# A change to a kernel

A Trainium2 kernel in raw Bass. Each change is traced through the code before it is run; then its result is given, and at the end why.

## The inputs

The reference program's inputs, by name, type and shape:

~~~text
L0_attn_x: float32 [16, 512, 256]
L0_attn_w_qkv: float32 [256, 3072]
L0_attn_w_out: float32 [1024, 256]
L0_attn_q_scale: float32 [64]
L0_attn_k_scale: float32 [64]
L0_ffn_weight_int8: int8 [256, 256]
L0_ffn_weight_scale: float32 [256, 1]
L0_ffn_bias: float32 [256]
L1_attn_wq: float32 [256, 16, 64]
L1_attn_bq: float32 [16, 64]
L1_attn_wk: float32 [256, 16, 64]
L1_attn_bk: float32 [16, 64]
L1_attn_wv: float32 [256, 16, 64]
L1_attn_bv: float32 [16, 64]
L1_attn_wo: float32 [16, 64, 256]
L1_attn_bo: float32 [256]
L1_ffn_fast_b: float32 [16, 16]
L1_ffn_w_fc: float32 [1024, 256]
L1_ffn_w_proj: float32 [256, 1024]
L1_ffn_u: float32 [1024, 16]
L1_ffn_v: float32 [16, 256]
L1_ffn_gate: float32 []
~~~

## The kernel

This version passes the check below. Parts that the changes do not touch are left out, as marked.

~~~python
import itertools
import math
from contextlib import ExitStack
import numpy as np
import concourse.bass as bass
from concourse import mybir
from concourse.alu_op_type import AluOpType as ALU
F32 = mybir.dt.float32
F32R = mybir.dt.float32r
BF16 = mybir.dt.bfloat16
INT8, INT32 = (mybir.dt.int8, mybir.dt.int32)
ACT = mybir.ActivationFunctionType
AX = mybir.AxisListType
P = 128
B, S, DIM = (16, 512, 256)
TT = S // P
DC = DIM // P
HEADS, DH = (16, 64)
PAIRS = HEADS // 2
PW = 2 * DH
WS = 128
NW = S // WS
HD = HEADS * DH
HC = HD // P
# ... lines 25 to 36 left out
def semaphores(nc, prefix, *names):
    return {name: nc.alloc_semaphore(f"{prefix}_{name}") for name in names}
# ... lines 39 to 79 left out
        e.tensor_tensor(self.shift[:, :], self.minus[:, :], self.rs[:, :], ALU.mult).then_inc(g['shift_pool'], 1)
    def apply(self, e, unit, rows, tiles=range(TT), done=True):
        g = self.sems
        e.wait_ge(g['shift_pool'], unit + 1)
        for t in tiles:
            last = e.activation(rows[:, t, :], rows[:, t, :], ACT.Identity, bias=self.shift[:, t:t + 1],
                scale=self.rs[:, t:t + 1])
        if done:
            last.then_inc(g['y_act'], 1)
def broadcast_rows(ap, n):
    return ap.rearrange('(a n) -> a n', a=1).to_broadcast([P, n])
def run_attention(nc, io, mem, psum):
# ... lines 92 to 98 stand in the diff
        'rot_pool', 'raw_dve', 'ss_dve', 'rl_act', 'rn_act', 'kn_pool', 'qt_pe', 'qt_dve', 'kt_pe', 'kt_act',
        'sc_pe', 'sm_dve', 'e_act', 'rc_dve', 'exn_pool', 't_pe', 'pt_act', 'pt_dve', 'pv_pe', 'ot_act', 'op_pe',
        'op_dve', 'y_out', 'w1_act', 'w1_pool', 'scale_in', 'trig_in', 'sc_dve', 'ident_in', 'wo_in', 'trig_dve', 'zero_pool',
        'mask_pool', 'wh_act', 'wl_pool', 'wl_dve')
    norm = Norm(nc, 'ln1', mem)
    whi, wlo, xhi, xlo = (mem['whi'], mem['wlo'], mem['xhi'], mem['xlo'])
    ident, wo, qT, kT, v, ot = (mem['ident'], mem['wo'], mem['qT'], mem['kT'], mem['v'], mem['ot'])
    sm, ex, pt, nm, rs, rc = (mem['sm'], mem['ex'], mem['pt'], mem['nm'], mem['rs'], mem['rc'])
    ra, rb, qr, sq, ss, rl, rn = (mem[k] for k in ('ra', 'rb', 'qr', 'sq', 'ss', 'rl', 'rn'))
    def span(w):
        lo, hi = (max(0, w - 1), min(NW - 1, w + 1))
        return lo, hi, (hi - lo + 1) * WS
    def rows(h):
        return slice(h * DH, (h + 1) * DH)
# ... lines 113 to 124 left out
    class Half:
        def __init__(self, b, p, u, first, last):
            self.b, self.p, self.u, self.first, self.last = (b, p, u, first, last)
            self.pair = PAIRS * b + p
            self.window, self.w = (NW * self.pair + 2 * u, 2 * u)
            self.next_window, self.next_w = (self.window + 2, 2 - 2 * u)
            self.next_par = (p + u) % 2
        def has_next(self):
            return not (self.last and (self.p, self.u) == (PAIRS - 1, 1))
        def has_pair(self, k):
            return not (self.last and self.p + k >= PAIRS or self.first and self.p + k < 0)
        def at(self, p, u):
            return (self.p, self.u) == (p, u)
    def run_halves(e, body):
        for b in range(B):
            for p in range(PAIRS):
# ... lines 141 to 144 left out
    w_raw = [mem['stage'][:, :], flat(mem['ot'])[:, 0:3 * HD]]
    def piece_columns(k):
        return slice(PIECES[k][0] * 3 * PW, (PIECES[k][-1] + 1) * 3 * PW)
    RAW_UNDER = {0: 3, 3: 4, 4: 5}
    x_first = [nc.alloc_semaphore(f'att_x_first{k}') for k in range(2)]
    def dma_piece(e, k, c):
        e.dma_start(w_raw[c][:, piece_columns(k)], io['wqkv0'][:, c, piece_columns(k)]).then_inc(w_in[k], 16)
    def act_weights_high(e, k):
        e.wait_ge(w_in[k], 16 * DC)
        for c in range(DC):
            e.activation(whi[:, c, piece_columns(k)], w_raw[c][:, piece_columns(k)],
                ACT.Copy).then_inc(g['wh_act'], 1)
    def weights_low(e, k, c, event):
        e.wait_ge(g['wh_act'], DC * k + c + 1)
        e.tensor_tensor(wlo[:, c, piece_columns(k)], w_raw[c][:, piece_columns(k)],
            whi[:, c, piece_columns(k)].bitcast(F32), ALU.subtract).then_inc(g[event], 1)
    def pool_weights_low(e, k):
        weights_low(e, k, 0, 'wl_pool')
# ... lines 163 to 178 left out
    def dve_tables(e):
        e.wait_ge(g['scale_in'], 32)
        e.wait_ge(g['trig_in'], 16)
        scales = mem['scales'][:, :, :].rearrange('p k d -> p (k d)').unsqueeze(1).to_broadcast([P, TT, 2 * DH])
        for j in range(2):
            last = e.tensor_tensor(pair_tables(mem['rot'], j), pair_tables(mem['trig'], j), scales, ALU.mult)
        last.then_inc(g['trig_dve'], 1)
        e.wait_ge(g['trig_dve'], 1)
    def pair_tables(t, j):
        return t[:, :, 2 * j:2 * j + 2, :].rearrange('p t k d -> p t (k d)')
    def rotary(t, j):
        return mem['rot'][:, t, 2 * j:2 * j + 2, :].unsqueeze(2).to_broadcast([P, 2, 2, DH])
    w1_in = [nc.alloc_semaphore(f'att_w1_in{k}') for k in range(2)]
    W1_FIRST, W1_COUNT = (8, 2 * DC * 2)
    w1_hi, w1_lo = (mem[k][:, :, :, :].rearrange('p w c n -> p (w c n)') for k in ('w1_hi', 'w1_lo'))
    w1_raw = [flat(mem['xin'])[:, k * 512:(k + 1) * 512] for k in range(2)]
    def w1_columns(k):
        return slice(k * 512, (k + 1) * 512)
# ... lines 197 to 228 stand in the diff
            last.then_inc(g['pj_pe'], 1)
    def pe_q_transpose(e, n, m, par):
        e.wait_ge(g['rot_pool'], TT * m + TT)
        if due(n):
            e.wait_ge(g['ot_act'], n)
        for t in range(TT):
            last = e.transpose(QK[:, t * P:(t + 1) * P], qr[par][:, t, 0:PW], ident[:, :])
        last.then_inc(g['qt_pe'], 1)
    def pe_k_transpose(e, m, par):
        e.wait_ge(g['qt_dve'], m + 1)
        e.wait_ge(g['kn_pool'], m + 1)
        for t in range(TT):
            last = e.transpose(QK[:, t * P:(t + 1) * P], qr[par][:, t, PW:2 * PW], ident[:, :])
        last.then_inc(g['kt_pe'], 1)
    def pe_scores(e, i, m, par, w):
# ... lines 244 to 247 left out
        for j in range(2):
# ... lines 249 to 253 left out
            for h in range(2):
                for a in range(2):
                    first, wide = (a * DH, width - DH) if lo < w + j < hi else (0, width)
                    queries = (w + j) * WS + a * DH
                    last = e.matmul(SC[j][h][a * DH:(a + 1) * DH, first:first + wide],
                        qT[par][rows(h), queries:queries + DH],
                        kT[par][rows(h), lo * WS + first:lo * WS + first + wide], start=True, stop=True)
                last.then_inc(g['sc_pe'], 1)
    def pe_transpose_weights(e, i, w, h, follows):
        lo, hi, width = span(w)
        e.wait_ge(g['exn_pool'], 2 * i + h + 1)
        if due(i) and not (h and spare(i)):
            e.wait_ge(g['pt_dve' if h else 'pt_act'], i)
        if h and spare(i):
# ... lines 268 to 275 stand in the diff
            last = e.transpose(tp_bank(h, i)[:, k * P:(k + 1) * P], ex[h][w][:, k * P:(k + 1) * P], ident[:, :])
        last.then_inc(g['t_pe'], 1)
    def pe_values(e, n, p):
        for k in range(NW):
            lo, hi, width = span(k)
            if k in (0, 2):
                e.wait_ge(g['pt_act'], NW * n + NW - 1 + k // 2)
                e.wait_ge(g['pt_dve'], NW * n + (NW if k or spare(NW * n + NW - 1) else NW - 1))
            for h in range(2):
                last = e.matmul(QK[rows(h), lo * WS:(hi + 1) * WS], v[p % 4][:, k, rows(h)], pt_keys(h, k),
                    start=k == 0, stop=k == NW - 1, skip_group_check=True)
        last.then_inc(g['pv_pe'], 1)
    def pe_out_project(e, seq, k):
        if k:
            e.wait_ge(g['op_dve'], 2 * seq + 1)
        elif seq == 0:
            e.wait_ge(g['wo_in'], 16)
        for t in range(2):
            for c in range(HC):
                last = e.matmul(QK[:, t * DIM:(t + 1) * DIM], ot[:, c, (2 * k + t) * P:(2 * k + t + 1) * P],
                    wo[:, c, :], start=c == 0, stop=c == HC - 1)
        last.then_inc(g['op_pe'], 1)
    def pe_half(e, at):
        n, p, u, i, w = (at.pair, at.p, at.u, at.window, at.w)
        seq, pair = (at.b + (p + 2) // PAIRS, (p + 2) % PAIRS)
# ... lines 301 to 318 stand in the diff
            pe_transpose_weights(e, i, w, 0, at.has_next())
            if at.has_pair(2):
                pe_project(e, seq, n + 2, pair, w, 0)
                pe_project(e, seq, n + 2, pair, w, 1)
            pe_transpose_weights(e, i, w, 1, at.has_next())
# ... lines 324 to 340 stand in the diff
                pe_project(e, seq, n + 2, pair, w + 1, 1)
        else:
            pe_transpose_weights(e, i, w, 0, at.has_next())
            if at.has_pair(2):
                pe_project(e, seq, n + 2, pair, w, 0)
                pe_project(e, seq, n + 2, pair, w, 1)
            pe_transpose_weights(e, i, w, 1, at.has_next())
            if at.at(0, 1) and not at.first:
                pe_out_project(e, at.b - 1, 1)
            pe_transpose_weights(e, i + 1, w + 1, 0, at.has_next())
            if at.has_pair(2) and p == 0:
                pe_project(e, seq, n + 2, pair, w + 1, 0)
            pe_transpose_weights(e, i + 1, w + 1, 1, at.has_next())
            if at.has_pair(2) and p:
                pe_project(e, seq, n + 2, pair, w + 1, 0)
            if at.has_pair(2):
# ... lines 357 to 366 stand in the diff
        e.activation(sq[:, t, :], PJ[t % 2][:, 0:2 * PW], ACT.Square).then_inc(g['sq_act'], 1)
    def act_norms(e, m, par):
        e.wait_ge(g['ss_dve'], m + 1)
        e.activation(rl[:, :], ss[:, 1, :], ACT.Ln).then_inc(g['rl_act'], 1)
        e.wait_ge(g['rl_act'], m + 1)
        e.activation(rn[:, par, :], rl[:, :], ACT.Exp, scale=-0.5).then_inc(g['rn_act'], 1)
    def act_k_evacuate(e, m, par):
        e.wait_ge(g['kt_pe'], m + 1)
        e.activation(kT[par][:, :], QK[:, :], ACT.Copy).then_inc(g['kt_act'], 1)
    def act_exp(e, i, w, h):
        lo, hi, width = span(w)
        e.wait_ge(g['sm_dve'], 2 * i + h + 1)
        e.activation(ex[h][w][:, 0:width], sm[h][w % 2][:, 0:width], ACT.Exp, bias=nm[:, w, h:h + 1], scale=-1.0,
            accum_out=rs[:, w, h:h + 1]).then_inc(g['e_act'], 1)
    def act_evacuate_weights(e, i, w):
        lo, hi, width = span(w)
        e.wait_ge(g['t_pe'], 2 * i + 1)
        e.activation(pt_window(0, w), blocks(TP, w), ACT.Copy).then_inc(g['pt_act'], 1)
    def act_o_evacuate(e, n, p):
# ... lines 386 to 388 left out
        e.activation(ot[:, p, :], QK[:, :], ACT.Copy).then_inc(g['ot_act'], 1)
    def act_next_weights(e, k):
        e.wait_ge(w1_in[k % 2], 16 * (k // 2 + 1))
        e.activation(w1_hi[:, w1_columns(k)], w1_raw[k % 2], ACT.Copy).then_inc(g['w1_act'], 1)
    def act_half(e, at):
        n, p, u, i, w = (at.pair, at.p, at.u, at.window, at.w)
        ahead, next_i, next_w = (at.has_next(), at.next_window, at.next_w)
        if u == 0:
            if at.has_pair(1):
                act_project(e, n + 1, (p + 1) % PAIRS, 3)
            if i and spare(i - 1):
                act_exp(e, i + 1, w + 1, 1)
            if at.has_pair(-1):
                act_o_evacuate(e, n - 1, (p - 1) % PAIRS)
            if at.has_pair(1):
# ... lines 404 to 410 left out
            if at.has_pair(2):
                act_project(e, n + 2, (p + 2) % PAIRS, w)
            if at.has_pair(1):
                act_k_evacuate(e, n + 1, (p + 1) % 2)
            act_evacuate_weights(e, i + 1, w + 1)
            if ahead:
                act_exp(e, next_i + 1, next_w + 1, 1)
        else:
            if at.has_pair(2):
                act_project(e, n + 2, (p + 2) % PAIRS, 1)
            if p in (3, 4) and not at.first:
                norm.apply(e, at.b - 1, mem['res'], (2 * p - 6,), False)
# ... lines 423 to 433 stand in the diff
                act_project(e, n + 2, (p + 2) % PAIRS, w)
            if ahead:
                act_exp(e, next_i, next_w, 1)
                act_exp(e, next_i + 1, next_w + 1, 0)
            act_evacuate_weights(e, i + 1, w + 1)
            if ahead and not spare(i + 1):
                act_exp(e, next_i + 1, next_w + 1, 1)
        if at.first and (at.at(0, 0) or at.at(2, 0)):
# ... lines 442 to 451 stand in the diff
            e.wait_ge(g['rot_pool'], TT * m + t - 1)
        heads = 'p (k h d) -> p k h d'
        qk = PJ[t % 2][:, 0:2 * PW].rearrange(heads, k=2, h=2)
        e.tensor_tensor(ra[:, t % 2, :].rearrange(heads, k=2, h=2), qk, rotary(t, 0), ALU.mult)
        last = e.tensor_tensor(rb[:, t % 2, :].rearrange(heads, k=2, h=2), qk, rotary(t, 1), ALU.mult)
        last.then_inc(g['rot_dve'], 1)
    def dve_norms(e, m):
        e.wait_ge(g['sq_act'], TT * m + TT)
        e.tensor_reduce(ss[:, 0, :], sq[:, :, :].rearrange('p t (h d) -> p (t h) d', d=DH), AX.X,
            ALU.add).then_inc(g['raw_dve'], 1)
        e.wait_ge(g['raw_dve'], m + 1)
        e.tensor_scalar(ss[:, 1, :], ss[:, 0, :], NORM_FLOOR ** 2, None, ALU.max).then_inc(g['ss_dve'], 1)
    def dve_q_evacuate(e, m, par):
        e.wait_ge(g['qt_pe'], m + 1)
        e.tensor_copy(qT[par][:, :], QK[:, :]).then_inc(g['qt_dve'], 1)
# ... lines 467 to 483 left out
    def dve_residual(e, seq, k):
# ... lines 485 to 489 left out
        e.tensor_tensor(halves(mem['res'], k), QK[:, :], halves(mem['xres'], k), ALU.add).then_inc(g['op_dve'], 1)
    def dve_stats(e, seq, k, close=True):
        e.wait_ge(g['op_dve'], 2 * seq + k + 1)
        norm.stats(e, seq, mem['res'], (2 * k, 2 * k + 1), close)
    def dve_amax(e, seq, t):
        if t == 0:
            e.wait_ge(norm.sems['y_act'], seq + 1)
        col = TT * seq + t
        e.tensor_reduce(mem['amax'][:, col:col + 1], mem['res'][:, t, :], AX.X, ALU.max, apply_absolute_value=True)
    def dve_half(e, at):
        n, p, u, i, w = (at.pair, at.p, at.u, at.window, at.w)
        ahead, next_i, next_w, par = (at.has_next(), at.next_window, at.next_w, at.next_par)
        out = at.at(0, 1) and not at.first
        if u == 0 and at.has_pair(1):
            dve_rotate(e, n + 1, 3)
        if u == 0 and i and spare(i - 1):
            dve_reciprocals(e, i + 1, w + 1)
        if u == 0 and at.has_pair(1):
            dve_norms(e, n + 1)
        if u == 1 and at.has_pair(2):
            dve_rotate(e, n + 2, 1)
# ... lines 511 to 521 stand in the diff
            dve_mask_max(e, next_i + 1, par, next_w + 1, 0)
        if out:
            dve_residual(e, at.b - 1, 0)
        dve_evacuate_weights(e, i, w)
        if ahead and u == 1 and spare(i + 1):
            dve_evacuate_weights(e, i + 1, w + 1)
            if at.has_pair(2):
                dve_rotate(e, n + 2, w)
            dve_mask_max(e, next_i + 1, par, next_w + 1, 1)
            dve_reciprocals(e, next_i, next_w)
        else:
            if ahead:
# ... lines 534 to 539 left out
            if u == 0 and at.has_pair(2):
# ... lines 541 to 543 left out
            if u == 1 and at.has_pair(2):
# ... lines 545 to 551 left out
        if not at.first:
            for t, step in enumerate(((5, 0), (6, 0), (7, 0), (7, 1))):
# ... lines 554 to 560 left out
    def pool_k_norm(e, m, par):
        e.wait_ge(g['rn_act'], m + 1)
        e.wait_ge(g['rot_pool'], TT * m + TT)
        keys = qr[par][:, :, PW:2 * PW].rearrange('p t (h d) -> p t h d', d=DH)
        factor = rn[:, par, :].rearrange('p (t h) -> p t h', t=TT)[:, :, 2:4]
        e.tensor_tensor(keys, keys, factor.unsqueeze(3).to_broadcast([P, TT, 2, DH]),
# ... lines 567 to 573 left out
    def pool_next_weights(e, k):
        e.wait_ge(g['w1_act'], k + 1)
        e.tensor_tensor(w1_lo[:, w1_columns(k)], w1_raw[k % 2], w1_hi[:, w1_columns(k)].bitcast(F32),
            ALU.subtract).then_inc(g['w1_pool'], 1)
    def pool_half(e, at):
        n, p, u, i, w = (at.pair, at.p, at.u, at.window, at.w)
        if u == 0 and at.has_pair(1):
            pool_rotate(e, n + 1, (p + 1) % 2, 3)
        if u == 0 and i and spare(i - 1):
            pool_softmax(e, i + 1, w + 1)
        if u == 0 and at.has_pair(1):
            pool_k_norm(e, n + 1, (p + 1) % 2)
        if u == 1 and at.has_pair(2):
# ... lines 587 to 589 left out
        if at.has_next() and u == 1 and spare(i + 1):
            if at.has_pair(2):
                pool_rotate(e, n + 2, p % 2, w)
            pool_softmax(e, at.next_window, at.next_w)
        else:
            if at.has_next():
                pool_softmax(e, at.next_window, at.next_w)
                pool_softmax(e, at.next_window + 1, at.next_w + 1)
            if at.has_pair(2):
                pool_rotate(e, n + 2, p % 2, w)
        if at.first and (at.at(0, 1) or at.at(2, 1)):
            pool_weights_low(e, 3 + p // 2)
        if w1_piece(at) is not None:
            pool_next_weights(e, w1_piece(at))
    x_tiles = io['x'].rearrange('(b t p) d -> b p t d', t=TT, p=P)
    y_tiles = io['y1'].rearrange('(b t p) d -> b p t d', t=TT, p=P)
    with nc.Block() as block:
# ... lines 607 to 613 stand in the diff
                e.dma_start(mem['xres'][:, :, :], x_tiles[seq]).then_inc(g['x_keep'], 16)
            def store(seq):
                e.wait_ge(norm.sems['y_act'], seq + 1)
                e.dma_start(y_tiles[seq + 1], mem['res'][:, :, :]).then_inc(g['y_out'], 16)
            for k in range(2):
                e.dma_start(mem['xin'][:, 2 * k:2 * k + 2, :], x_tiles[0][:, 2 * k:2 * k + 2]).then_inc(x_first[k],
                    16)
            for k in range(len(PIECES)):
                dma_piece(e, k, 0)
                if k == 0:
                    e.dma_start(mem['trig'], io['trig'].rearrange('(t p) k d -> p t k d',
                        p=P)).then_inc(g['trig_in'], 16)
            for signal in w_in:
                e.wait_ge(signal, 16 * DC)
            e.dma_start(mem['wo'][:, :, :], io['wo0'].rearrange('(c p) n -> p c n', p=P)).then_inc(g['wo_in'], 16)
            e.dma_start(mem['xres'][:, :, :], x_tiles[0]).then_inc(g['x_keep'], 16)
            load(1)
            for b in range(B - 2):
                load(b + 2)
# ... lines 633 to 639 stand in the diff
                    store(B - 2)
                if k >= 2:
                    e.wait_ge(g['w1_pool'], k - 1)
                e.dma_start(w1_raw[k % 2], raw[:, w1_columns(k)]).then_inc(w1_in[k % 2], 16)
            store(B - 1)
            e.wait_ge(g['y_out'], 16 * B)
            e.wait_ge(g['x_in'], 16 * (B - 1))
            for signal in w1_in:
                e.wait_ge(signal, 16 * (W1_COUNT // 2))
        @block.gpsimd
        def _(e):
            pool_mask(e)
# ... lines 652 to 659 left out
                pool_rotate(e, 1, 1, t)
            for w in range(2):
                pool_softmax(e, w, w)
            run_halves(e, pool_half)
            norm.rstd(e, B - 1)
        @block.scalar
        def _(e):
            e.dma_start(mem['ident'][:, :], io['ident']).then_inc(g['ident_in'], 16)
            dma_piece(e, 0, 1)
            for c, name in enumerate(('q_scale', 'k_scale')):
                e.dma_start(mem['scales'][:, c, :], broadcast_rows(io[name], DH)).then_inc(g['scale_in'], 16)
            e.preload_act_table_set('natural_log_exp_and_others')
# ... lines 672 to 678 stand in the diff
                if t == 1:
                    act_weights_high(e, 1)
            act_weights_high(e, 2)
            act_norms(e, 0, 0)
            for t in range(TT - 1):
                act_project(e, 1, 1, t)
            act_k_evacuate(e, 0, 0)
            for w in range(2):
                for h in range(2):
                    act_exp(e, w, w, h)
            run_halves(e, act_half)
            act_o_evacuate(e, B * PAIRS - 1, PAIRS - 1)
            norm.apply(e, B - 1, mem['res'])
        @block.vector
# ... lines 693 to 699 stand in the diff
                dve_rotate(e, 0, t)
                if t == 1:
                    dve_weights_low(e, 1)
            dve_norms(e, 0)
            for t in range(2):
                dve_rotate(e, 1, t)
            dve_q_evacuate(e, 0, 0)
            dve_weights_low(e, 2)
            dve_rotate(e, 1, 2)
            e.wait_ge(g['mask_pool'], 2)
            for w in range(2):
                for h in range(2):
                    dve_mask_max(e, w, 0, w, h)
            for w in range(2):
                dve_reciprocals(e, w, w)
            run_halves(e, dve_half)
            for k in range(2):
                dve_residual(e, B - 1, k)
                dve_stats(e, B - 1, k)
            for t in range(TT):
                dve_amax(e, B - 1, t)
# ... lines 721 to 727 stand in the diff
            pe_q_transpose(e, 0, 0, 0)
            for c in range(DC):
                pe_project(e, 0, 1, 1, 2, c)
            pe_k_transpose(e, 0, 0)
            for c in range(DC):
                pe_project(e, 0, 1, 1, 3, c)
            pe_scores(e, 0, 0, 0, 0)
            run_halves(e, pe_half)
            pe_values(e, B * PAIRS - 1, PAIRS - 1)
            e.wait_ge(g['ot_act'], B * PAIRS)
            for k in range(2):
                pe_out_project(e, B - 1, k)
# ... lines 740 to 752 stand in the diff
    mem['v'] = [sb(f'v{i}', [P, TT, PW]) for i in range(4)]
    mem['weights'] = sb('pt', [P, 2 * NW * 3 * WS])
    pt = mem['weights'][:, :].rearrange('p (h k n) -> p h k n', h=2, k=NW)
    mem['pt'] = [pt[:, h, :, :] for h in range(2)]
    for k, n in dict(sm=2, ex=4).items():
        mem[k] = [[sb(f'{k}{h}{i}', [P, 3 * WS]) for i in range(n)] for h in range(2)]
    mem.update(shared)
    mem['trig'] = flat(mem['res']).rearrange('p (t k d) -> p t k d', t=TT, k=4)
    return mem
def attention_psum(nc, stack):
    def ps(name):
        return stack.enter_context(nc.psum_tensor(name, [P, 512], F32))
# ... lines 765 to 767 left out
def run_layers(nc, io, mem, psum):
# ... lines 769 to 775 left out
    i = semaphores(nc, 'in', 'int8', 'rows', 'fc', 'bias', 'rank', 'proj', 'wo', 'wq')
# ... lines 777 to 780 left out
    ident, xs = (mem['ident'], mem['xs'])
# ... lines 782 to 785 left out
    def kv_unit(b, c):
        return (b + 1, c - 1) if c else (b, HC - 1)
    def at_unit(b, c):
        return (b, c - 1) if c else (b - 1, HC - 1)
    def out_unit(b, c):
        return (b, c - 2) if c >= 2 else (b - 1, HC - 2 + c)
# ... lines 792 to 805 left out
    def row_pair(name):
        return mem[name][:, :].unsqueeze(1).to_broadcast([P, 2, DIM])
# ... lines 808 to 819 left out
    def dve_begin(e):
        e.tensor_reduce(mem['top'][:, 0:1], mem['amax'][:, :], AX.X, ALU.max).then_inc(w['top_dve'], 1)
        e.tensor_copy(mem['ident16'][:, :], ident[:, :])
# ... lines 823 to 840 left out
    def dve_fc_scales(e):
# ... lines 842 to 846 left out
        dve_scales(e, FC, DIM)
# ... lines 848 to 852 left out
    def dve_fc_tern(e, h):
        for c in range(4):
            last = e.scalar_tensor_tensor(fc_tern[h][:, c, :], fc_rows[h][:, c, :],
                st[:, 2, 4 * h + c:4 * h + c + 1],
                fc_less[h][:, c, :], ALU.is_gt, ALU.subtract)
        link(e, last)
    def dve_fc_difference(e):
        for h in range(2):
            last = e.tensor_tensor(fc_less[h], fc_tern[h], fc_rows[h], ALU.subtract)
# ... lines 862 to 885 left out
    def dve_fc_low(e, c):
        for k in range(2):
            cols = slice(k * 512, (k + 1) * 512)
            e.wait_ge(w['fhi_act'], 2 * c + k + 1)
            last = e.tensor_tensor(mem['flo'][:, c, cols], fc_t[c][:, cols], mem['fhi'][:, c, cols].bitcast(F32),
                ALU.subtract)
# ... lines 892 to 904 left out
    def dve_proj_tern(e):
        for c in range(DC):
            last = e.scalar_tensor_tensor(proj_tern[c], proj_rows[c], st[:, 2, c:c + 1], proj_less[c], ALU.is_gt,
                ALU.subtract)
        last.then_inc(w['tern_dve'], 1)
        e.wait_ge(w['set_pool'], 1)
        for c in range(DC):
            last = e.tensor_scalar(mem['diag'][:, c * P:(c + 1) * P], ident[:, :], st[:, 1, c:c + 1], None,
# ... lines 913 to 942 left out
    def pe_begin(e):
        e.wait_ge(w['top_dve'], 1)
        e.transpose(T[:, 0:P], mem['top'][:, 0:1].to_broadcast([P, P]), ident[:, :]).then_inc(w['top_pe'], 1)
    def pe_fc_transpose(e, n):
# ... lines 947 to 950 left out
        for c in range(4):
            last = e.transpose(D[n % 2][:, c * P:(c + 1) * P], fc_tern[h][:, c, t * P:(t + 1) * P], ident[:, :])
# ... lines 953 to 966 left out
    def pe_proj_transpose(e, n):
# ... lines 968 to 972 left out
        for k, (t, c) in enumerate(itertools.product(range(2), range(2))):
            last = e.transpose(D[n % 2][:, k * P:(k + 1) * P], proj_tern[c][:, (2 * n + t) * P:(2 * n + t + 1) * P],
                ident[:, :])
        last.then_inc(w['tr_pe'], 1)
    def pe_proj_scales(e):
        e.wait_ge(w['tr_act'], 7)
        e.wait_ge(w['diag_dve'], 1)
        e.matmul(D[0][:, 0:DIM], mem['ones'], mem['diag'], start=True, stop=True).then_inc(w['psc_pe'], 1)
# ... lines 981 to 993 left out
    def act_fc_rows(e, n):
        t, h = divmod(n, 2)
        e.wait_ge(w['tr_pe'], n + 1)
        e.activation(fc_t[t][:, h * 512:(h + 1) * 512], D[n % 2][:, :], ACT.Copy).then_inc(w['tr_act'], 1)
    def act_fc_high(e, c):
        for k in range(2):
            e.wait_ge(w['lr_dve'], 2 * c + k + 1)
            cols = slice(k * 512, (k + 1) * 512)
            e.activation(mem['fhi'][:, c, cols], fc_t[c][:, cols], ACT.Copy).then_inc(w['fhi_act'], 1)
    def act_proj_rows(e, n):
        e.wait_ge(w['tr_pe'], 4 + n + 1)
        e.activation(halves(mem['proj_t'], n), D[n % 2][:, :], ACT.Copy).then_inc(w['tr_act'], 1)
# ... lines 1006 to 1008 left out
    def act_query_weights(e, c, cols):
        e.wait_ge(i['wq'], 32)
        e.activation(mem['wq_hi'][:, c, cols], mem['wq_raw'][c][:, cols], ACT.Copy).then_inc(w['wq_act'],
            1)
    def act_weights(e, b, c):
# ... lines 1014 to 1025 left out
        if (b, c) == (0, 7):
            e.wait_ge(w['psc_pe'], 1)
            e.activation(mem['psc'][:, :], D[0][:, 0:DIM], ACT.Copy).then_inc(w['tr_act'], 1)
    def pool_query_weights(e, c, cols, n):
        e.wait_ge(w['wq_act'], n)
        e.tensor_tensor(mem['wq_lo'][:, c, cols], mem['wq_raw'][c][:, cols], mem['wq_hi'][:, c, cols].bitcast(F32),
            ALU.subtract).then_inc(w['wq_pool'], 1)
# ... lines 1033 to 1038 left out
    def act_out_weights(e, n):
        e.wait_ge(i['wo'], 16)
        e.activation(out_columns('wo_hi', n), out_columns('wo_raw', n), ACT.Copy).then_inc(w['wo_act'], 1)
    def pool_out_weights(e, n):
        e.wait_ge(w['wo_act'], n + 1)
        e.tensor_tensor(out_columns('wo_lo', n), out_columns('wo_raw', n), out_columns('wo_hi', n).bitcast(F32),
            ALU.subtract).then_inc(w['wo_pool'], 1)
# ... lines 1046 to 1056 left out
    def pe_split_product(e, bank, hi, lo, xhi, xlo, col):
        parts = [(a, x, c) for c in range(DC) for a, x in ((hi, xhi), (hi, xlo), (lo, xhi))]
        for k, (a, x, c) in enumerate(parts):
            last = e.matmul(bank[:, :], a[:, c, col * P:(col + 1) * P], x[:, c, :], start=k == 0,
# ... lines 1061 to 1069 left out
    def pe_round_transpose(e, s):
# ... lines 1071 to 1073 left out
        for c in range(DC):
            last = pe_rows_transpose(e, T16[:, c * S:(c + 1) * S], mem['xi'], c, mem['ident16'][:, :])
        last.then_inc(g['xi_pe'], 1)
    def pe_int8(e, s, k):
# ... lines 1078 to 1083 left out
        for t in (2 * k, 2 * k + 1):
            for c in range(DC):
                last = e.matmul(T[:, t % 2 * DIM:(t % 2 + 1) * DIM], mem['xi_t'][:, c, t * P:(t + 1) * P],
                    mem['w8'][:, c, :], start=c == 0, stop=c == DC - 1)
        last.then_inc(g['f0_pe'], 1)
    def pe_y2(e, s, c):
# ... lines 1090 to 1095 left out
        pe_rows_transpose(e, T, y2_rows(s), c, ident[:, :]).then_inc(g['y2_pe'], 1)
    def y3_bank(c):
        return Q_BANK if c else T
    def pe_y3(e, s, c):
        if c:
            if inside(s + 1):
                e.wait_ge(g['qu_dve'], HC * (s + 1) + HC)
            else:
                e.wait_ge(g['y3l_dve'], 2 * s)
        else:
# ... lines 1106 to 1108 left out
            elif inside(s + 2):
# ... lines 1110 to 1112 left out
        pe_rows_transpose(e, y3_bank(c), y3_rows(s), c, ident[:, :]).then_inc(g['y3_pe'], 1)
    def pe_k(e, s, c):
        if c == 0:
            e.wait_ge(g['y2l_dve'], 2 * s + 2)
        if due(HC * s + c):
            e.wait_ge(g['ku_dve'], HC * s + c)
        pe_chunk(e, 'k', K_BANK, s, c).then_inc(g['k_pe'], 1)
    def pe_v(e, s, c):
        if inside(s - 3):
            e.wait_ge(g['sq_dve'], FC * (s - 3) + c + 1)
        elif due(HC * s + c):
            e.wait_ge(g['v_dve'], HC * s + c)
        pe_chunk(e, 'v', V_BANK, s, c).then_inc(g['v_pe'], 1)
    def pe_q(e, s, c):
        if (s, c) == (0, 0):
            e.wait_ge(w['wq_pool'], 4)
        if due(HC * s + c):
            e.wait_ge(g['qu_dve'], HC * s + c)
# ... lines 1131 to 1133 left out
    def pe_rows_product(e, banks, parts, c):
        for t in range(TT):
            bank = banks[t // 2]
            for k, (xt, weight) in enumerate(parts):
                last = e.matmul(bank[:, t % 2 * DIM:(t % 2 + 1) * DIM], xt[:, t * P:(t + 1) * P], weight[:, c, :],
                    start=c == 0 and t % 2 == 0 and k == 0, stop=c == HC - 1 and k == len(parts) - 1,
                    skip_group_check=True)
        return last
    def pe_out(e, s, c):
        e.wait_ge(g['al_pool'], HC * s + c + 1)
# ... lines 1144 to 1155 left out
    def pe_up(e, s, c):
# ... lines 1157 to 1160 left out
        if inside(kv_unit(s + 2, c)[0]):
            e.wait_ge(g['v_dve'], HC * (s + 3) + c)
        elif (s, c) == (B - 3, 1):
            e.wait_ge(g['ku_dve'], HC * B)
# ... lines 1165 to 1204 left out
    def act_high(e, pe, out, bank, dst, s, c):
        e.wait_ge(g[pe], 2 * s + c + 1)
        e.activation(dst[:, c, :], bank[:, :], ACT.Copy).then_inc(g[out], 1)
# ... lines 1208 to 1213 left out
    def act_round_transposed(e, s):
# ... lines 1215 to 1217 left out
        e.activation(flat(mem['xi_t']), T16, ACT.Copy).then_inc(g['xi_act'], 1)
# ... lines 1219 to 1222 left out
    def act_k(e, s, c):
        if (s, c) == (0, 0):
            e.wait_ge(w['ready_dve'], 2)
        e.wait_ge(g['k_pe'], HC * s + c + 1)
        act_negative_exp(e, K_BANK, mem['ek'], c, 'nbk', 'kr_act', 'ke_act', HC * s + c)
    def act_q(e, s, c):
        e.wait_ge(g['q_pe'], HC * s + c + 1)
        if (s, c) == (0, 0):
            e.wait_ge(w['wo_pool'], 4)
        act_negative_exp(e, Q_BANK, mem['eq'], c, 'nbq', 'qr_act', 'qe_act', HC * s + c)
    def act_q_inverse(e, s, c):
        n = HC * s + c
# ... lines 1235 to 1248 left out
    def act_square_high(e, s, c):
# ... lines 1250 to 1253 left out
        e.activation(mem['rhi'][c % 2], mem['sq'][c % 2], ACT.Copy).then_inc(g['rh_act'], 1)
# ... lines 1255 to 1275 left out
        kv, at, square = (kv_unit(b, c), at_unit(b, c), square_unit(b, c))
# ... lines 1277 to 1337 left out
    def dve_low(e, act, out, bank, dst, hi, s, c):
        e.wait_ge(g[act], 2 * s + c + 1)
        e.tensor_tensor(dst[:, c, :], bank[:, :], hi[:, c, :].bitcast(F32), ALU.subtract).then_inc(g[out], 1)
    def dve_k(e, s, c):
        e.wait_ge(g['ke_act'], HC * s + c + 1)
        if due(HC * s + c):
            e.wait_ge(g['v_dve'], HC * s + c)
# ... lines 1345 to 1347 left out
    def dve_v(e, s, c):
        e.wait_ge(g['ku_dve'], HC * s + c + 1)
        e.wait_ge(g['v_pe'], HC * s + c + 1)
        e.scalar_tensor_tensor(mem['uk'], mem['uk'], 1.0, V_BANK[:, :], ALU.mult, ALU.mult,
            accum_out=mem['kv'][:, c:c + 1]).then_inc(g['v_dve'], 1)
    def dve_sums(e, s):
        e.wait_ge(g['v_dve'], HC * s + HC)
# ... lines 1355 to 1363 left out
    def dve_at(e, s, c):
        n = HC * s + c
# ... lines 1366 to 1374 left out
        e.tensor_scalar(mem['at'], mem['z'], factor, term, ALU.mult, ALU.add).then_inc(g['at_dve'], 1)
    def dve_q(e, s, c):
        n = HC * s + c
# ... lines 1378 to 1391 left out
    def dve_out_bias(e, s, k):
        e.wait_ge(g['o_pe'], HC * s + HC)
# ... lines 1394 to 1438 left out
        kv, at = (kv_unit(b, c), at_unit(b, c))
# ... lines 1440 to 1498 left out
    def pool_bias(e, s):
# ... lines 1500 to 1503 left out
        e.tensor_tensor(mem['y1'][:, :, :], mem['y1'][:, :, :],
            mem['bias'][:, :].unsqueeze(1).to_broadcast([P, TT, DIM]), ALU.add).then_inc(g['yb_pool'], 1)
# ... lines 1506 to 1524 left out
    def pool_at_low(e, s, c):
        n = HC * s + c
# ... lines 1527 to 1529 left out
        e.tensor_tensor(mem['alo'][c % 2], mem['at'], mem['ahi'][c % 2].bitcast(F32),
            ALU.subtract).then_inc(g['al_pool'], 1)
    def pool_square_low(e, s, c):
# ... lines 1533 to 1536 left out
        e.tensor_tensor(mem['rlo'][c % 2], mem['sq'][c % 2], mem['rhi'][c % 2].bitcast(F32),
            ALU.subtract).then_inc(g['rl_pool'], 1)
# ... lines 1539 to 1548 left out
        square, at = (square_unit(b, c), at_unit(b, c))
# ... lines 1550 to 1583 left out
    def all_steps(e, step):
        for b in range(FIRST, LAST + 1):
            for c in range(HC):
# ... lines 1587 to 1589 left out
    with nc.Block() as block:
        @block.sync
        def _(e):
            e.dma_start(mem['y1'][:, :, :], y1[1]).then_inc(g['y_in'], 16)
            e.dma_start(mem['w8raw'][:, :, :], io['w8'].rearrange('(c p) n -> p c n', p=P)).then_inc(i['int8'], 16)
            for name in ('ws', 'bias'):
                e.dma_start(mem[name][:, :], broadcast_rows(io[name], DIM)).then_inc(i['rows'], 16)
# ... lines 1597 to 1627 left out
        def _(e):
            for dst, src in ((mem['bq'][:, :], io['bq']), (mem['bk'][:, :], io['bk']), (mem['bv'][:, :], io['bv']),
                (mem['bo'][:, :], broadcast_rows(io['bo'], DIM))):
# ... lines 1631 to 1634 left out
            e.dma_start(mem['wo_raw'], io['wo1'].rearrange('(c p) n -> p c n', p=P)).then_inc(i['wo'], 16)
# ... lines 1636 to 1645 left out
def layers_memory(nc, stack, shared):
    def sb(name, shape, dt=F32):
        return stack.enter_context(nc.sbuf_tensor('b_' + name, shape, dt))
    mem = {k: sb(k, v) for k, v in dict(ring=[P, 11, S], y1=[P, TT, DIM], qf=[P, TT, DIM], ws=[P,
        DIM], bo=[P, DIM], bias=[P, DIM], psc=[P, DIM], g1=[P, 2, S], g2=[P, 2, S], half=[P, TT],
        eps=[P, 1], ln_eps=[P, 1], unround=[P, 1], xs=[P, 2], top=[P, 2], gate=[P, 1], wst=[P, 4,
            FC], nbq=[P, HC],
        nbk=[P, HC], bq=[P, HC], bk=[P, HC], one_bq=[P, HC], one_bk=[P, HC], bv=[P, HC], su=[P, 2, HC], kv=[P, HC],
        kb=[P, HC], ki=[P, HC], cc=[P, 2, HC], nc=[P, 2, HC], **Norm.buffers('ln2'), **Norm.buffers('ln3'),
        **Norm.buffers('ln4')).items()}
    mem['wq_hi'], mem['wq_lo'] = (sb(k, [P, DC, HD], F32R) for k in ('wq_hi', 'wq_lo'))
    mem['fhi'], mem['flo'] = (sb(k, [P, DC, HID], F32R) for k in ('fhi', 'flo'))
    mem['proj_t'] = sb('proj_t', [P, FC, DIM], F32R)
    for k, n in dict(y2=4, y3=3).items():
        mem[k] = [sb(f'{k}_{i}', [P, TT, DIM]) for i in range(n)]
    for k in ('y2hi', 'y2lo'):
        mem[k] = [sb(f'{k}{i}', [P, DC, S], F32R) for i in range(2)]
    mem['y3hi'], mem['y3lo'] = (sb(k, [P, DC, S], F32R) for k in ('y3hi', 'y3lo'))
    for k in ('rhi', 'rlo', 'ahi', 'alo'):
        mem[k] = [sb(f'{k}{i}', [P, S], F32R)[:, :] for i in range(2)]
    mem['wo_hi'], mem['wo_lo'] = (sb(k, [P, HC, DIM], F32R) for k in ('wo_hi', 'wo_lo'))
    mem['w8raw'] = sb('w8raw', [P, DC, DIM // 4], INT32)
    mem['w8'], mem['ident16'] = (sb('w8', [P, DC, DIM], BF16), sb('ident16', [P, P], BF16))
    mem['xi'], mem['xi_t'] = (sb('xi', [P, TT, DIM], BF16), sb('xi_t', [P, DC, S], BF16))
    ring = mem['ring']
    for i, k in enumerate(('at', 'z', 'uq', 'eq', 'r')):
        mem[k] = ring[:, i, :]
# ... lines 1673 to 1679 left out
    for k, pair in dict(rows=first, less=second, tern=third).items():
        mem['fc_' + k] = [t.rearrange('p (c n) -> p c n', n=DIM) for t in pair]
# ... lines 1682 to 1689 left out
def layers_psum(nc, stack):
    def ps(name):
        return stack.enter_context(nc.psum_tensor(name, [P, 512], F32))
    return {'a': [ps(k) for k in ('k', 'v_up', 'q')], 'o': [ps('out0'), ps('out1')],
        'd': [ps('down0'), ps('down1')], 't': ps('t')}
def build(nc, io):
    with ExitStack() as both:
        shared = {k: both.enter_context(nc.sbuf_tensor('s_' + k, v, F32)) for k,
            v in dict(amax=[P, TT * B], ident=[P,
            P]).items()}
        for k in ('w1_hi', 'w1_lo'):
            shared[k] = both.enter_context(nc.sbuf_tensor('s_' + k, [P, 2, DC, HD], F32R))
        with ExitStack() as stack:
            mem, psum = (attention_memory(nc, stack, shared), attention_psum(nc, stack))
            run_attention(nc, io, mem, psum)
        with ExitStack() as stack:
            mem, psum = (layers_memory(nc, stack, shared), layers_psum(nc, stack))
            run_layers(nc, io, mem, psum)
def pair_columns(w):
    w = w.reshape(DC, P, 3, PAIRS, PW).transpose(1, 0, 3, 2, 4)
    return np.ascontiguousarray(w.reshape(P, DC, 3 * HD))
def rotary_tables():
    inv_freq = (1.0 / 10000.0 ** (np.arange(0, DH, 2, dtype=np.float32) / DH)).astype(np.float32)
    n = np.arange(S)[:, None]
    sign = np.where(np.arange(DH) < DH // 2, -1.0, 1.0)
# ... lines 1715 to 1719 left out
def chunk_columns(w):
    w = np.stack(w).reshape(3, DC, P, HD)
    return np.ascontiguousarray(w.transpose(2, 0, 1, 3).reshape(P, 3 * DC, HD))
def chunk_bias(v):
    return np.ascontiguousarray(v.reshape(HC, P).T)
def kernel(**inputs):
# ... lines 1726 to 1728 left out
    arrays = {'x': a['L0_attn_x'].reshape(B * S, DIM), 'wqkv0': pair_columns(a['L0_attn_w_qkv']),
        'wo0': a['L0_attn_w_out'], 'q_scale': a['L0_attn_q_scale'], 'k_scale': a['L0_attn_k_scale'],
        'trig': rotary_tables(), 'ident': np.eye(P, dtype=np.float32),
        'w8': np.ascontiguousarray(a['L0_ffn_weight_int8'].T).view(np.int32),
        'ws': a['L0_ffn_weight_scale'].reshape(DIM), 'bias': a['L0_ffn_bias'],
        'wqkv1': chunk_columns([a['L1_attn_wq'], a['L1_attn_wk'], a['L1_attn_wv']]),
        'bq': chunk_bias(a['L1_attn_bq']), 'bk': chunk_bias(a['L1_attn_bk']), 'bv': chunk_bias(a['L1_attn_bv']),
        'wo1': a['L1_attn_wo'].reshape(HD, DIM), 'bo': a['L1_attn_bo'], 'fast_b': a['L1_ffn_fast_b'],
# ... lines 1737 to 1741 left out
    io['y1'] = nc.dram_tensor('y1', ((B + 1) * S, DIM), F32, kind='Internal').ap()
    io['out'] = nc.dram_tensor('out', (B * S, DIM), F32, kind='ExternalOutput').ap()
    build(nc, io)
    result = run_bass_kernel_spmd(nc, [arrays], core_ids=[0])
    return result.results[0]['out'].reshape(B, S, DIM)
~~~

## The check

Each version is built for the chip and then run in the instruction-level simulator with its race detector on. The run must end, and the outputs must be finite and agree with the reference within bounds. A version can fail by a data race, a semaphore race, a deadlock, NaN or inf, wrong values, a read of memory that it has not written, or a refusal by the build. The simulator fills memory that was never written with NaN and refuses most reads of bytes that still belong to an earlier tile.

## Change 1, to the kernel above

~~~diff
--- before.py
+++ after.py
@@ -92,7 +92,10 @@
     SC, TP, PJ, QK = (psum['sc'], psum['tp'], psum['pj'], psum['qk'])
     def spare(i):
         pair, w = divmod(i, NW)
-        return w == 3 and pair % PAIRS not in (0, 6)
+        return w == 3 and pair % PAIRS != 0
+    X_TILE = {1: 0, 2: 1, 5: 2, 6: 3}
+    def x_count(seq, t):
+        return 2 + TT * (seq - 1) + t + 1
     def tp_bank(h, i):
         return TP if h == 0 else QK if spare(i) else SC[0][0]
     g = semaphores(nc, 'att', 'x_in', 'x_keep', 'xt_pe', 'xh_act', 'xl_dve', 'pj_pe', 'sq_act', 'rot_dve',
@@ -197,32 +200,34 @@
     def w1_piece(at):
         k = 2 * at.p + at.u - W1_FIRST
         return k if at.last and 0 <= k < W1_COUNT else None
-    def x_bank(seq, k):
-        return TP if (seq, k) == (0, 1) else QK
-    def pe_x(e, seq, k):
-        if seq:
-            e.wait_ge(g['x_in'], 16 * seq)
-        else:
-            e.wait_ge(x_first[k], 16)
-        if (seq, k) == (0, 0):
+    def first_bank(k):
+        return TP if k else QK
+    def pe_first_x(e, k):
+        e.wait_ge(x_first[k], 16)
+        if k == 0:
             e.wait_ge(g['ident_in'], 16)
         for c in range(DC):
             for t in range(2):
                 col = (2 * c + t) * P
-                last = e.transpose(x_bank(seq, k)[:, col:col + P], mem['xin'][:, 2 * k + t, c * P:(c + 1) * P],
+                last = e.transpose(first_bank(k)[:, col:col + P], mem['xin'][:, 2 * k + t, c * P:(c + 1) * P],
                     ident[:, :])
         last.then_inc(g['xt_pe'], 1)
+    def pe_x(e, seq, t):
+        e.wait_ge(g['x_in'], 16 * seq)
+        for c in range(DC):
+            last = e.transpose(QK[:, c * P:(c + 1) * P], mem['xin'][:, t, c * P:(c + 1) * P], ident[:, :])
+        last.then_inc(g['xt_pe'], 1)
     def pe_project(e, seq, m, p, t, c):
-        if p == 0 and t % 2 == 0 and c == 0:
-            e.wait_ge(g['xl_dve'], 2 * seq + 1 + t // 2)
+        if p == 0 and c == 0:
+            e.wait_ge(g['xl_dve'], x_count(seq, t) if seq else 1 + t // 2)
         if c == 0 and due(TT * m + t - 1):
             e.wait_ge(g['rot_dve'], TT * m + t - 1)
         if (seq, t, c) == (0, 0, 0):
             piece = [p in pairs for pairs in PIECES].index(True)
             e.wait_ge(g['wl_pool'], piece + 1)
             e.wait_ge(g['wl_dve'], piece + 1)
-        for k, (a, w) in enumerate(((xhi, whi), (xhi, wlo), (xlo, whi))):
-            last = e.matmul(PJ[t % 2][:, 0:3 * PW], a[:, c, t * P:(t + 1) * P],
+        for k, (a, w) in enumerate(((0, whi), (0, wlo), (1, whi))):
+            last = e.matmul(PJ[t % 2][:, 0:3 * PW], (xhi, xlo)[a][seq % 2][:, c, t * P:(t + 1) * P],
                 w[:, c, p * 3 * PW:(p + 1) * 3 * PW], start=c == 0 and k == 0, stop=c == DC - 1 and k == 2,
                 skip_group_check=True)
         if c == DC - 1:
@@ -268,8 +273,8 @@
             seq, p = divmod(i // NW, PAIRS)
             if due(i // NW):
                 e.wait_ge(g['ot_act'], i // NW)
-            if p == 5 and seq + 1 < B:
-                e.wait_ge(g['xl_dve'], 2 * (seq + 1) + 1)
+            if p in X_TILE and seq + 1 < B:
+                e.wait_ge(g['xl_dve'], x_count(seq + 1, X_TILE[p]))
         elif h and w % 2 == 0 and follows:
             e.wait_ge(g['sm_dve'], 2 * (i + 2) + 1)
         for k in range(hi - lo + 1):
@@ -301,18 +306,13 @@
         if u == 0 and at.has_pair(-1):
             if p == 1 and not at.first:
                 e.wait_ge(g['op_dve'], 2 * at.b)
-            if p == 6 and not at.last:
-                e.wait_ge(g['xl_dve'], 2 * (at.b + 1) + 1)
             pe_values(e, n - 1, (p - 1) % PAIRS)
         if at.has_next():
             pe_scores(e, at.next_window, n + u, at.next_par, at.next_w)
         if at.at(0, 1) and not at.first:
             pe_out_project(e, at.b - 1, 0)
-        if not at.last:
-            if at.at(5, 1):
-                pe_x(e, at.b + 1, 0)
-            if at.at(6, 1):
-                pe_x(e, at.b + 1, 1)
+        if u == 1 and p in X_TILE and not at.last:
+            pe_x(e, at.b + 1, X_TILE[p])
         if u == 0:
             if at.has_pair(1):
                 pe_q_transpose(e, n, n + 1, (p + 1) % 2)
@@ -324,17 +324,6 @@
             if at.has_pair(1):
                 pe_k_transpose(e, n + 1, (p + 1) % 2)
             pe_transpose_weights(e, i + 1, w + 1, 0, at.has_next())
-            pe_transpose_weights(e, i + 1, w + 1, 1, at.has_next())
-            if at.has_pair(2):
-                pe_project(e, seq, n + 2, pair, w + 1, 0)
-                pe_project(e, seq, n + 2, pair, w + 1, 1)
-        elif at.at(6, 1):
-            pe_transpose_weights(e, i, w, 0, at.has_next())
-            pe_transpose_weights(e, i, w, 1, at.has_next())
-            pe_transpose_weights(e, i + 1, w + 1, 0, at.has_next())
-            if at.has_pair(2):
-                pe_project(e, seq, n + 2, pair, w, 0)
-                pe_project(e, seq, n + 2, pair, w, 1)
             pe_transpose_weights(e, i + 1, w + 1, 1, at.has_next())
             if at.has_pair(2):
                 pe_project(e, seq, n + 2, pair, w + 1, 0)
@@ -357,10 +346,19 @@
                 pe_project(e, seq, n + 2, pair, w + 1, 1)
     def token_half(t, k):
         return t[:, :, 2 * k * P:(2 * k + 2) * P]
-    def act_x(e, seq, k):
-        e.wait_ge(g['xt_pe'], 2 * seq + k + 1)
-        e.activation(token_half(xhi, k), x_bank(seq, k)[:, :].rearrange('p (c n) -> p c n', c=DC),
+    def token_tile(t, seq, k):
+        return t[seq % 2][:, :, k * P:(k + 1) * P]
+    def tile_columns():
+        return QK[:, 0:DC * P].rearrange('p (c n) -> p c n', c=DC)
+    def act_first_x(e, k):
+        e.wait_ge(g['xt_pe'], k + 1)
+        e.activation(token_half(xhi[0], k), first_bank(k)[:, :].rearrange('p (c n) -> p c n', c=DC),
             ACT.Copy).then_inc(g['xh_act'], 1)
+    def act_x(e, seq, t):
+        e.wait_ge(g['xt_pe'], x_count(seq, t))
+        if (seq, t) == (1, 0):
+            e.wait_ge(g['wl_pool'], 4)
+        e.activation(token_tile(xhi, seq, t), tile_columns(), ACT.Copy).then_inc(g['xh_act'], 1)
     def act_project(e, m, p, t):
         e.wait_ge(g['pj_pe'], TT * m + t + 1)
         e.activation(v[p % 4][:, t, :], PJ[t % 2][:, 2 * PW:3 * PW], ACT.Copy)
@@ -423,11 +421,8 @@
             act_evacuate_weights(e, i, w)
             if p in (3, 4) and not at.first:
                 norm.apply(e, at.b - 1, mem['res'], (2 * p - 5,), p == 4)
-            if not at.last:
-                if at.at(5, 1):
-                    act_x(e, at.b + 1, 0)
-                if at.at(6, 1):
-                    act_x(e, at.b + 1, 1)
+            if p in X_TILE and not at.last:
+                act_x(e, at.b + 1, X_TILE[p])
             if ahead:
                 act_exp(e, next_i, next_w, 0)
             if at.has_pair(2):
@@ -442,10 +437,14 @@
             act_weights_high(e, 3 + p // 2)
         if w1_piece(at) is not None:
             act_next_weights(e, w1_piece(at))
-    def dve_x(e, seq, k):
-        e.wait_ge(g['xh_act'], 2 * seq + k + 1)
-        e.tensor_tensor(token_half(xlo, k), x_bank(seq, k)[:, :].rearrange('p (c n) -> p c n', c=DC),
-            token_half(xhi, k).bitcast(F32), ALU.subtract).then_inc(g['xl_dve'], 1)
+    def dve_first_x(e, k):
+        e.wait_ge(g['xh_act'], k + 1)
+        e.tensor_tensor(token_half(xlo[0], k), first_bank(k)[:, :].rearrange('p (c n) -> p c n', c=DC),
+            token_half(xhi[0], k).bitcast(F32), ALU.subtract).then_inc(g['xl_dve'], 1)
+    def dve_x(e, seq, t):
+        e.wait_ge(g['xh_act'], x_count(seq, t))
+        e.tensor_tensor(token_tile(xlo, seq, t), tile_columns(), token_tile(xhi, seq, t).bitcast(F32),
+            ALU.subtract).then_inc(g['xl_dve'], 1)
     def dve_rotate(e, m, t):
         e.wait_ge(g['sq_act'], TT * m + t + 1)
         if due(TT * m + t - 1):
@@ -511,11 +510,8 @@
         if ahead:
             dve_mask_max(e, next_i, par, next_w, 0)
             dve_mask_max(e, next_i, par, next_w, 1)
-        if not at.last:
-            if at.at(5, 1):
-                dve_x(e, at.b + 1, 0)
-            if at.at(6, 1):
-                dve_x(e, at.b + 1, 1)
+        if u == 1 and p in X_TILE and not at.last:
+            dve_x(e, at.b + 1, X_TILE[p])
         if u == 0 and at.has_pair(1):
             dve_q_evacuate(e, n + 1, (p + 1) % 2)
         if ahead:
@@ -607,7 +603,7 @@
         @block.sync
         def _(e):
             def load(seq):
-                e.wait_ge(g['xt_pe'], 2 * seq)
+                e.wait_ge(g['xt_pe'], x_count(seq - 1, TT - 1))
                 e.dma_start(mem['xin'][:, :, :], x_tiles[seq]).then_inc(g['x_in'], 16)
             def keep(seq):
                 e.wait_ge(g['op_dve'], 2 * seq)
@@ -633,7 +629,7 @@
                 keep(b + 1)
                 store(b)
             keep(B - 1)
-            e.wait_ge(g['xt_pe'], 2 * B)
+            e.wait_ge(g['xt_pe'], x_count(B - 1, TT - 1))
             raw = io['wqkv1'][:, DC:3 * DC, :].rearrange('p k n -> p (k n)')
             for k in range(W1_COUNT):
                 if k == 4:
@@ -672,7 +668,7 @@
             for k in range(1, len(PIECES)):
                 dma_piece(e, k, 1)
             for k in range(2):
-                act_x(e, 0, k)
+                act_first_x(e, k)
             act_weights_high(e, 0)
             for t in range(TT):
                 act_project(e, 0, 0, t)
@@ -693,7 +689,7 @@
         def _(e):
             dve_score_banks(e)
             for k in range(2):
-                dve_x(e, 0, k)
+                dve_first_x(e, k)
             dve_weights_low(e, 0)
             dve_tables(e)
             for t in range(TT):
@@ -721,7 +717,7 @@
         @block.tensor
         def _(e):
             for k in range(2):
-                pe_x(e, 0, k)
+                pe_first_x(e, k)
             for m, t in [(0, 0), (0, 1), (0, 2), (0, 3), (1, 0), (1, 1)]:
                 for c in range(DC):
                     pe_project(e, 0, m, m, t, c)
@@ -740,13 +736,17 @@
 def attention_memory(nc, stack, shared):
     def sb(name, shape, dt=F32):
         return stack.enter_context(nc.sbuf_tensor('a_' + name, shape, dt))
-    mem = {k: sb(k, v) for k, v in dict(scales=[P, 2, DH], rot=[P, TT, 4, DH], stage=[P, 3 * HD], wo=[P, HC, DIM],
+    mem = {k: sb(k, v) for k, v in dict(scales=[P, 2, DH], rot=[P, TT, 4, DH], wo=[P, HC, DIM],
         ot=[P, PAIRS, S], mask=[P, 3 * WS], half=[P, TT * 4], xin=[P, TT, DIM], xres=[P, TT, DIM], res=[P, TT,
             DIM], ra=[P, 2, 2 * PW], rb=[P, 2, 2 * PW],
         sq=[P, TT, 2 * PW], ss=[P, 2, TT * 4], rl=[P, TT * 4], rn=[P, 2, TT * 4], nm=[P, NW, 2], rs=[P, NW, 2],
         rc=[P, NW, 2], **Norm.buffers('ln1')).items()}
     mem['whi'], mem['wlo'] = (sb(k, [P, DC, 3 * HD], F32R) for k in ('whi', 'wlo'))
-    mem['xhi'], mem['xlo'] = (sb(k, [P, DC, S], F32R) for k in ('xhi', 'xlo'))
+    with ExitStack() as raw:
+        mem['stage'] = raw.enter_context(nc.sbuf_tensor('a_stage', [P, 3 * HD], F32))
+    for k in ('xhi', 'xlo'):
+        mem[k] = [sb(f'{k}{i}', [P, DC, S], F32R) for i in range(2)]
+    sb('spare', [P, 2 * S])
     for k in ('qT', 'kT'):
         mem[k] = [sb(f'{k}{i}', [P, S]) for i in range(2)]
     mem['qr'] = [sb(f'qr{i}', [P, TT, 2 * PW]) for i in range(2)]
~~~

### Trace

1. Hunks in order.
   - `spare`: pair 6 of a sequence now has a spare last window; `X_TILE` and `x_count` are new.
   - `first_bank`, `pe_first_x` and `pe_x`: sequence 0 keeps two half loads (QK, TP); later sequences do one token tile per pair into QK columns 0 to 255. `xt_pe`, `xh_act` and `xl_dve` are recounted.
   - `pe_project`: waits per tile and takes `(xhi, xlo)[a][seq % 2]`.
   - `pe_transpose_weights`: waits `xl_dve` at p in {1, 2, 5, 6}.
   - `pe_half`: the `xl_dve` wait at p == 6 and the (6, 1) branch go; `pe_x` sits at u == 1.
   - `act_first_x`, `act_x`, `dve_first_x`, `dve_x` and their call sites.
   - Sync: the `xt_pe` waits of `load` and of the tail.
   - `attention_memory`: `stage` is allocated inside a short `with ExitStack() as raw`, then xhi0, xhi1, xlo0, xlo1 and `spare` are allocated.

2. Counts. `x_count(0, 3)` = 2 + 4·(−1) + 4 = 2, so `load(1)` waits `xt_pe` ≥ 2, which is both first halves. `x_count(1, 0)` = 3, `x_count(1, 3)` = 6, so `load(2)` waits 6. The last is `x_count(15, 3)` = 2 + 56 + 4 = 62, and the increments are 2 + 15·4 = 62. `xh_act` and `xl_dve` grow by the same rule. In `pe_project`, sequence 0 keeps `1 + t // 2`. These counts agree.

3. Can PE wait for a tile that is made too late? Projection of pair 0 of the next sequence runs while p = 6, since `pair` = (6 + 2) % 8 = 0. At (6, 0) w = 0, so tiles 0 and 1 are needed; they came at (1, 1) and (2, 1). At (6, 1) w = 2, so tiles 2 and 3 are needed; tile 2 came at (5, 1), and `pe_x(e, at.b + 1, 3)` is issued at (6, 1) before any projection of that half. ACT runs `act_x` before `act_project(e, n + 2, ..., w)`, and DVE runs `dve_x` before the mask work of `next_i + 1`. No cycle appears in the printed lines.

4. Does removing the (6, 1) branch leave a window unserved? The `else` branch does windows i and i + 1, h = 0 and 1, and projects w and w + 1. With `spare(i + 1)` true at p = 6, the ACT, DVE and Pool branches all key on `spare(i + 1)`, and the second head's transposes go to QK through `tp_bank`. Before that, `if p in X_TILE and seq + 1 < B` waits `x_count(seq + 1, 3)` on `xl_dve`, so QK is drained of the x tile first. Both readers matter: DVE's subtraction itself waits for ACT's copy through `xh_act`, so `xl_dve` covers both. This closes.

5. Is QK free when `pe_x` writes at (1, 1)? At u == 0 the K transposes went into QK and ACT's `act_k_evacuate` reads them. The wait that would cover this is in `pe_scores`, lines 244 to 247, which are left out; nothing is guessed about it. The verdict does not rest on it.

6. Operands. `act_x` reads PSUM and writes F32R in SBUF. `dve_x` takes one PSUM input and one SBUF input; the Trainium skill (PSUM page) permits at most one PSUM tensor input on VectorE, so it is legal. `tile_columns` covers 256 fp32 in one bank, column c·128 + n, matching `QK[:, c * P:(c + 1) * P]`. This closes.

7. Memory. Per partition, `stage` is 3·1024·4 = 12288 bytes. Each of xhi0, xhi1, xlo0, xlo1 is 2·512·4 = 4096 bytes, and `spare` is 1024·4 = 4096. Call the address after `wlo` A. `stage` takes A to A + 12288. The inner `with` ends directly, which deallocates it, while `mem['stage']` stays in use. The loop `for k in ('xhi', 'xlo')` then allocates in the order xhi0 (A to A + 4096), xhi1 (to A + 8192), xlo0 (to A + 12288), xlo1 (to A + 16384), `spare` (to A + 20480). The total equals the old 12288 + 8192 = 20480, so no space is added.

8. So which of these may share bytes with `stage`? xhi1 first gets written by `act_x(1, 0)`, which waits `e.wait_ge(g['wl_pool'], 4)`; that guard is for sharing with raw weights. The guard covers only buffer index 1. Yet xhi0 and xlo0 also lie on `stage`, at its columns 0 to 1023 and 2048 to 3071, while xlo1 lies outside it.

9. First writes at those addresses. Sync issues the two `xin` loads, then `dma_piece(e, 0, 0)`: `e.dma_start(w_raw[c][:, piece_columns(k)], ...)` with `w_raw[0] = mem['stage'][:, :]`, into columns from 0 on. It waits on nothing. ACT runs `act_first_x(e, 0)`: `e.wait_ge(g['xt_pe'], k + 1)`, then writes `token_half(xhi[0], 0)`, which is floats 0 to 255 and 512 to 767 from A. Does `xt_pe` order this against the piece's DMA? It says only that PE transposed `xin`, which needs `x_first[0]` and `ident_in`. ACT does not wait `w_in[0]` until `act_weights_high(e, 0)`, after both `act_first_x` calls.

10. Could queue order help? The DMA is on the sync queue and the write is on ACT. The Trainium skill (DMA page) gives only the completion semaphore as an order. None is waited on, so the DMA write and the ACT write to the same bytes are unordered.

11. Values are also lost: either the weights overwrite xhi0 or xhi0 overwrites the raw weights of pair 0, which `act_weights_high(e, 0)` then reads. The same holds for `dve_first_x` writing xlo0 against the later pieces in columns 2048 on. Sequence 0 projects from xhi0 and xlo0 during pairs whose raw pieces are still in `stage`.

12. Does some other placement rescue it? Only an allocator that does not reuse the released bytes at once would. The language frees a tensor on leaving its context, and the later `layers_memory` relies on the same reuse. The closing of `raw` and the guard on `wl_pool` show that reuse is counted on.

13. Ranking. The counting and ordering hunks close where visible. The fault is the allocation order: buffer 0 of both halves sits on the live raw weights. It is met in the first microseconds of the run, on every schedule, as an unordered DMA write and ACT write. Wrong values or a refused read of another tensor's bytes would follow, but the race detector should speak first. The forecast is a data race.

Verdict before the run: it fails with a data race (chance of passing: 5 in 100).

### Result

The version read memory that it had not written, or went out of bounds.

~~~text
RuntimeError: Attempt to read data for sbuf tensor a_stage (id: 36) accessed memory that's potentially conflicting with
  - a_xhi0 (line 738, 
~~~

## Trying a fix

Steps 8 and 13 found it: the message, cut after line 738, names a read of `a_stage` conflicting with `a_xhi0`, the buffer without a guard. `xhi0` and `xlo0` need bytes outside `stage`; only `xhi1`, `xlo1` and `spare` may reuse its 12288 bytes, as the `wl_pool` guard expects.

~~~diff
--- before.py
+++ after.py
@@ -743,8 +743,10 @@
         rc=[P, NW, 2], **Norm.buffers('ln1')).items()}
     mem['whi'], mem['wlo'] = (sb(k, [P, DC, 3 * HD], F32R) for k in ('whi', 'wlo'))
+    for k in ('xhi', 'xlo'):
+        mem[k] = [sb(f'{k}0', [P, DC, S], F32R)]
     with ExitStack() as raw:
         mem['stage'] = raw.enter_context(nc.sbuf_tensor('a_stage', [P, 3 * HD], F32))
     for k in ('xhi', 'xlo'):
-        mem[k] = [sb(f'{k}{i}', [P, DC, S], F32R) for i in range(2)]
+        mem[k].append(sb(f'{k}1', [P, DC, S], F32R))
     sb('spare', [P, 2 * S])
     for k in ('qT', 'kT'):
~~~

Buffer 0 now precedes `stage`, so `xhi0` and `xlo0` cannot touch raw weights. `xhi1`, `xlo1` and `spare` fill 3 · 4096 = 12288 bytes, and the total stays 20480. `xhi1` and `xlo1` end at column 2048; the last raw piece likely starts at 2304, under the unwritten `spare`, so four `wl_pool` counts suffice. The `PIECES` boundaries are left out, and a hidden QK ordering fault remains possible, but the guard and the padding fit this layout. Chance of passing: 90 in 100.

The patched version passed the check.

The run confirms that moving `xhi0` and `xlo0` ahead of `stage` clears the refusal; the patched version was not run on a chip. The patch cures the fault and gives up no part of the change: the total stays 20480. The start of the last raw piece at column 2304 was a guess at the left-out `PIECES`, marked likely. Allocating the two buffers after `spare` would also keep them off `stage`.

## Why change 1 failed

The check's rule, a refused read of bytes that belong to another tensor, decides the case. Before the change `stage` was a tensor of its own for the whole of `run_attention`, so no x buffer could lie on it and the start-up order of writes and reads did not matter.

A chip would compute wrong values: raw weights and token data share bytes. The piece's DMA and ACT's write have no completion wait between them, which the Trainium skill's DMA page requires for an order.

The trace in hindsight. Steps 7 to 11 found the right bytes, and step 13 went wrong in ranking. It named the outcome, "a refused read of another tensor's bytes would follow, but the race detector should speak first", and then chose a data race. That precedence was assumed: nothing printed says that an unordered pair of writes is reported ahead of an ownership refusal.

The check's own text says that the simulator "refuses most reads of bytes that still belong to an earlier tile". The printed order on one engine, `act_first_x(e, k)` and then `act_weights_high(e, 0)`, brings a read of this kind very early in the run, although here the other tensor is allocated after `stage`. The unordered DMA write of step 10 is real in the code, but no run shown reports it.

Step 11's second overlap is gone from the patched version, where `spare` covers floats 2048 to 3071.

To carry over. When a tensor's context closes while its handle is still used, lay out the following allocations in bytes and check each one's first write against the old tensor's last read of the same bytes; if such a write can come before that read and the bytes still belong to the new tensor at the read, expect the simulator's refusal of the old tensor's read, and a race as well where nothing orders the two tensors' accesses.
